# A change to a kernel

A Trainium2 kernel in raw Bass. Each change is traced through the code before it is run; then its result is given, and at the end why.

## The inputs

The reference program's inputs, by name, type and shape:

~~~text
x: float32 [3125, 256]
src: int32 [53125]
dst: int32 [53125]
L0_gnn_W1: float32 [256, 256]
L0_gnn_b1: float32 [256]
L0_gnn_W2: float32 [256, 256]
L0_gnn_b2: float32 [256]
L0_ffn_Wr: float32 [256, 8]
L0_ffn_br: float32 [8]
L0_ffn_ln_g: float32 [8, 256]
L0_ffn_ln_b: float32 [8, 256]
L0_ffn_W1: float32 [8, 256, 1024]
L0_ffn_b1: float32 [8, 1024]
L0_ffn_W2: float32 [8, 1024, 256]
L0_ffn_b2: float32 [8, 256]
L1_gnn_W: float32 [8, 256, 32]
L1_gnn_a: float32 [8, 160]
L1_ffn_gate_w: float32 [256, 16]
L1_ffn_gate_b: float32 [16]
L1_ffn_w1: float32 [16, 256, 512]
L1_ffn_b1: float32 [16, 512]
L1_ffn_w2: float32 [16, 512, 256]
L1_ffn_b2: float32 [16, 256]
L1_ffn_gamma: float32 [256]
L1_ffn_beta: float32 [256]
~~~

## The kernel

This version passes the check below. Parts that the changes do not touch are left out, as marked.

~~~python
import concourse.bass as bass
from concourse import mybir
from contextlib import ExitStack
F32 = mybir.dt.float32
BF16 = mybir.dt.bfloat16
FP16 = mybir.dt.float16
I32 = mybir.dt.int32
ALU = mybir.AluOpType
ACT = mybir.ActivationFunctionType
AX = mybir.AxisListType.X
P = 128
N, D, E = 3125, 256, 53125
KD = D // P
# ... lines 14 to 19 left out
HALF = 10
SLOTS = 2 * HALF
LENT = 16
PAIRS = SLOTS // 2
# ... lines 24 to 73 left out
    def sb(self, name, shape, dt=F32):
        return self.ctx.enter_context(self.nc.sbuf_tensor(f"{self.stage}_{name}", shape, dt))
    def ps(self, name, dt=F32):
        return self.ctx.enter_context(self.nc.psum_tensor(f"{self.stage}_{name}", [P, 512], dt))
# ... lines 78 to 87 left out
def per_tile(ap, inner):
    return ap.unsqueeze(2).to_broadcast([P, NT, inner])
def tile_of(x, t):
    return x[:, bass.ds(t, 1), :].rearrange("p t d -> p (t d)")
def idle_products(nc, c, bank, count):
    for _ in range(count):
        nc.tensor.matmul(bank[:, 0:4 * P].rearrange("p (r e) -> p r e", e=P), c["ones_b"][:, :], c["before_b"][:, :].unsqueeze(1).to_broadcast([P, 4, P]),
                         start=True, stop=True)
class Norm:
# ... lines 97 to 145 left out
    def write(self, nc, x, z, t):
        return nc.scalar.activation(tile_of(z, t), tile_of(x, t), ACT.Identity,
# ... lines 148 to 152 left out
def constants(nc, c):
    with Names(nc, "const") as m:
# ... lines 155 to 158 left out
        with nc.Block() as block:
# ... lines 160 to 184 left out
            def _(ve):
# ... lines 186 to 191 left out
                nc.vector.tensor_copy(c["before_b"][:, :], c["before"][:, :])
                nc.vector.tensor_copy(c["ones_b"][:, :], c["ones"][:, :]).then_inc(copied, 1)
                ve.wait_ge(copied, 1)
def sort_edges(nc, c, e, o, a, x, w, low_d):
# ... lines 196 to 201 left out
    with Names(nc, "sort") as m:
# ... lines 203 to 219 left out
        earlier = m.sb("earlier", [P, DEPTH, PIECE * P], FP16)
# ... lines 221 to 244 left out
        ps = [m.ps(f"ps{i}") for i in range(4)]
# ... lines 246 to 268 left out
        with nc.Block() as block:
# ... lines 270 to 298 left out
            def _(act):
# ... lines 300 to 305 left out
                def make(n, s):
# ... lines 307 to 311 left out
                    for j in range(first, PIECE):
                        last = nc.scalar.activation(same[:, s, j * P:(j + 1) * P], c["count_h"][:, 0:P], ACT.Abs, scale=-1.0,
# ... lines 314 to 349 left out
            def _(pe):
# ... lines 351 to 358 left out
                with pe.Fori(0, NP // DEPTH) as i:
                    for s in range(DEPTH):
# ... lines 361 to 366 left out
                        for j in range(PIECE):
                            last = nc.tensor.matmul(by_bin(ps[s][:, j * BINS:PIECE * BINS]), same[:, s, j * P:(j + 1) * P],
                                                    tiles[:, s, j * BINS:(j + 1) * BINS].unsqueeze(1).to_broadcast([P, PIECE - j, BINS]),
                                                    start=(j == 0), stop=(j == PIECE - 1))
                        last.then_inc(counted, 1)
                def square(n, s):
                    pe.wait_ge(lane_ready, n + 1)
                    for g, (lo, hi) in enumerate(GROUPS):
                        pe.wait_ge(earlier_ready, NG * n + g + 1)
                        pe.sem_inc(tick, 1)
                        nc.tensor.matmul(sq[g][:, 0:(hi - lo) * P].rearrange("p (c e) -> p c e", e=P), ident_h[:, :],
                                         later_h[:, :].unsqueeze(1).to_broadcast([P, hi - lo, P]), start=True, stop=False)
# ... lines 379 to 400 left out
                nc.tensor.matmul(ps_x[:, BINS:2 * BINS], c["before"][:, :], total[:, :], start=True, stop=True)
# ... lines 402 to 417 left out
            def _(ve):
# ... lines 419 to 422 left out
                nc.vector.tensor_scalar(later_h[:, :], c["before"][:, :], -1.0, None, ALU.add).then_inc(named, 1)
# ... lines 424 to 441 left out
                with ve.Fori(0, NP // DEPTH) as i:
                    for s in range(DEPTH):
                        n = DEPTH * i + s
                        mine = PIECE - LATER[s]
                        nc.vector.tensor_tensor(in_tile[:, bass.ds(n * PIECE, PIECE), :], tile_col[:, bass.ds(n * PIECE, PIECE)].unsqueeze(2).to_broadcast([P, PIECE, BINS]),
                                                c["count_h"][:, 0:BINS].unsqueeze(1).to_broadcast([P, PIECE, BINS]), ALU.is_equal).then_inc(tiled, 1)
                        ve.wait_ge(counted, n + 1)
                        nc.vector.tensor_tensor(same[:, s, 0:mine * P].rearrange("p (c e) -> p c e", e=P),
                                                low_col[:, bass.ds(n * PIECE, mine)].unsqueeze(2).to_broadcast([P, mine, P]),
                                                c["count_h"][:, 0:P].unsqueeze(1).to_broadcast([P, mine, P]), ALU.is_equal).then_inc(hot_ready, 1)
# ... lines 452 to 455 left out
                def blend(n, s):
                    nc.vector.tensor_copy(high[:, s, :], base_high[:, bass.ds(n, 1), :].rearrange("p n t -> p (n t)"))
                    nc.vector.tensor_tensor(by_bin(rest[:, s, :]), local[:, bass.ds(n, 1), 0:PIECE, :].rearrange("p n c t -> p (n c) t"),
                                            base_rest[:, bass.ds(n, 1), :].to_broadcast([P, PIECE, BINS]), ALU.add).then_inc(rest_ready, 1)
# ... lines 460 to 499 left out
                nc.vector.tensor_tensor(base[:, :, :], begun[:, :, 0:NP].rearrange("p t n -> p n t"),
                                        start[:, :].unsqueeze(1).to_broadcast([P, NP, BINS]), ALU.add)
# ... lines 502 to 560 left out
def place_edges(nc, c, e, o, w, x, y_d):
    dst_f, pos_q, pos_r = o["dst_f"], o["pos_q"], o["pos_r"]
    with Names(nc, "place") as m:
        nothing = m.sb("nothing", [P, QP], FP16)
# ... lines 565 to 580 left out
        with nc.Block() as block:
# ... lines 582 to 617 left out
            def _(act):
                def normalize(t, s):
                    nc.scalar.activation(z[:, s, :], tile_of(x, t), ACT.Identity,
# ... lines 621 to 630 left out
                def lanes(t, b, h, again=True, between=lambda: None):
# ... lines 632 to 635 left out
                    for s in range(first, first + LANES):
                        last = nc.scalar.activation(lane_hot[:, b * PLACES + s, :], c["count_h"][:, 0:P], ACT.Abs, scale=-1.0, bias=pos_r[:, bass.ds(PLACES * t + s, 1)])
# ... lines 638 to 665 left out
            def _(pe):
# ... lines 667 to 680 left out
                def project(t, s, n):
                    mine, other = out_ps[s][:, 0:D], out_ps[s][:, D:2 * D]
                    if n == 0:
# ... lines 684 to 686 left out
                        nc.tensor.matmul(mine, c["ones_b"][0:BIAS_ROWS, :], bias_rows[:, :], start=False, stop=False)
# ... lines 688 to 712 left out
class Gather:
    def __init__(self, m, width, parts=(HALF,), rows=None):
# ... lines 715 to 717 left out
        self.landed = [m.gather_sem(f"landed{p}") for p in range(PAIRS)]
        self.freed = m.sem("freed")
    def pool(self, nc, pool, e, table):
        starts = [h * HALF + sum(self.parts[:n]) for h in range(2) for n in range(len(self.parts))]
# ... lines 722 to 731 left out
def aggregate(nc, c, e, table, slot_d, acc, bring, lent):
    banks = HALF // 2
    BEFORE = PAIRS
    turns = Q // SLOTS
    with Names(nc, "sum0") as m:
        g = Gather(m, D, rows=[lent[0][:, s, :] if s < LENT else lent[1][:, s - LENT, :] for s in range(SLOTS)])
        pick = [lent[1][:, SLOTS - LENT + h * HALF * P // D:SLOTS - LENT + (h + 1) * HALF * P // D, :].rearrange("p r d -> p (r d)").rearrange("p (s q) -> p s q", q=P)
                for h in range(2)]
        ps = [m.ps(f"ps{i}") for i in range(banks)]
# ... lines 741 to 753 left out
        with nc.Block() as block:
            @block.sync
            def _(sp):
# ... lines 757 to 760 left out
                for n, part in enumerate(bring):
                    sp.wait_ge(summed, BEFORE + PAIRS * (n + 1))
# ... lines 763 to 771 left out
            def _(act):
                nc.scalar.activation(acc[:, :], c["ones"][:, 0:1].to_broadcast([P, NT * D]), ACT.Copy, scale=0.0).then_inc(cleared, 1)
                act.wait_ge(slots_ready, 1)
                with act.Fori(0, turns) as i:
                    for h in range(2):
                        act.wait_ge(summed, PAIRS * i + HALF // 2 * (h + 1))
                        act.sem_inc(tick, 1)
                        for s in range(HALF):
                            last = nc.scalar.activation(pick[h][:, s, :], c["count_f"][:, 0:P], ACT.Abs, scale=-1.0,
                                                        bias=e["slot_src"][:, bass.ds((2 * i + h) * HALF + s, 1)])
# ... lines 782 to 786 left out
            def _(pe):
# ... lines 788 to 799 left out
                with pe.Fori(0, turns) as i:
                    for s in range(SLOTS):
                        k, h = SLOTS * i + s, s // HALF
                        if s % HALF == 0:
# ... lines 804 to 809 left out
                        last = nc.tensor.matmul(ps[s // 2 % banks][:, s % 2 * D:(s % 2 + 1) * D], pick[h][:, s % HALF, :], g.rows[s], start=True, stop=True)
# ... lines 811 to 864 left out
def aggregate_saved(nc, c, e, acc, odd, weight, saved_d):
    banks = HALF // 2
# ... lines 867 to 869 left out
    with Names(nc, "sum1") as m:
# ... lines 871 to 873 left out
        ps = [m.ps(f"ps{i}") for i in range(banks)]
        landed = [m.sem(f"landed{p}") for p in range(PAIRS)]
        apart, pick_ready, chosen, scaled_ready, summed, added, joined, weighed, tick = (
            m.sem(n) for n in ("apart", "pick_ready", "chosen", "scaled_ready", "summed", "added", "joined", "weighed", "tick"))
        count_ps = m.ps("count_ps")
        sums = (acc, odd)
        with nc.Block() as block:
            @block.sync
            def _(sp):
                def load(i, p):
                    h = p // (PAIRS // 2)
                    mine = slice(2 * p % HALF * HROW, (2 * p % HALF + 2) * HROW)
                    sp.dma_start(rows_in[:, 2 * p:2 * p + 2, :].rearrange("p s w -> p (s w)"),
                                 saved_d[bass.ds(2 * i + h, 1), :, mine].rearrange("o p w -> p (o w)")).then_inc(landed[p], 16)
                for p in range(PAIRS):
                    load(0, p)
                with sp.Fori(1, turns) as i:
                    for p in range(PAIRS):
                        sp.wait_ge(scaled_ready, PAIRS * i - PAIRS + p + 1)
                        load(i, p)
            @block.gpsimd
            def _(pool):
                def scale(i, p):
                    nc.gpsimd.tensor_tensor(scaled[:, 2 * p:2 * p + 2, 0:D].rearrange("p s (h d) -> p s h d", d=HD),
                                            rows_in[:, 2 * p:2 * p + 2, 0:D].rearrange("p s (h d) -> p s h d", d=HD),
                                            weight[:, bass.ds((PAIRS * i + p) * 2 * HEADS, 2 * HEADS)].rearrange("p (s h) -> p s h", h=HEADS).unsqueeze(3).to_broadcast([P, 2, HEADS, HD]),
                                            ALU.mult).then_inc(scaled_ready, 1)
                for p in range(PAIRS):
                    pool.wait_ge(landed[p], 16)
                    scale(0, p)
                with pool.Fori(1, turns) as i:
                    for p in range(PAIRS):
# ... lines 906 to 910 left out
            def _(act):
                def choose(i, f):
                    n = 4 * i + f
                    for s in range(MINE):
                        last = nc.scalar.activation(pick[:, f, s, :], c["count_f"][:, 0:P], ACT.Abs, scale=-1.0,
# ... lines 916 to 931 left out
            def _(pe):
                with pe.Fori(0, turns) as i:
                    for s in range(SLOTS):
# ... lines 935 to 940 left out
                        if s % 2 == 0:
                            pe.wait_ge(scaled_ready, PAIRS * i + s // 2 + 1)
# ... lines 943 to 946 left out
            def _(ve):
# ... lines 948 to 974 left out
                nc.vector.tensor_tensor(acc[:, :], acc[:, :], odd[:, :], ALU.add).then_inc(joined, 1)
                ve.wait_ge(joined, 1)
def route(nc, layer, c, e, a, x, acc, r, w, gate, gate_bias, z_d, again, bring):
# ... lines 978 to 981 left out
    with Names(nc, f"route{tag}") as m:
# ... lines 983 to 1021 left out
        raw_ps, sum_ps = m.ps("raw_ps"), m.ps("sum_ps")
# ... lines 1023 to 1030 left out
        joined, shared, spots_known, divided = m.sem("joined"), m.sem("shared"), m.sem("spots_known"), m.sem("divided")
# ... lines 1032 to 1035 left out
        with nc.Block() as block:
# ... lines 1037 to 1047 left out
            def _(act):
# ... lines 1049 to 1064 left out
                for n, tiles in enumerate(groups):
                    for t in range(tiles.start, tiles.stop):
                        last = nc.scalar.activation(z[:, t, :], x[:, t, :], ACT.Identity, bias=z_shift[:, t:t + 1], scale=z_scale[:, t:t + 1])
# ... lines 1068 to 1075 left out
                for k in range(TOP):
                    for n, tiles in enumerate(groups[:SHARE]):
                        for t in range(tiles.start, tiles.stop):
                            last = nc.scalar.activation(lane_hot[:, k, t, :], c["count_f"][:, :], ACT.Abs, scale=-1.0, bias=pos_lane[:, k, t:t + 1])
# ... lines 1080 to 1083 left out
            def _(pe):
                def turn(n):
                    pe.wait_ge(joined, PAIRED[n][-1] + 1 if again else PAIRED[n][-1] // 5 + 1)
# ... lines 1087 to 1090 left out
                def multiply(n):
# ... lines 1092 to 1097 left out
                    idle_products(nc, c, total_ps[1], 1 if again else 2)
                idle_products(nc, c, total_ps[1], 8 if again else 28)
# ... lines 1100 to 1102 left out
                for j in range(KD):
                    last = nc.tensor.matmul(sum_ps[:, 0:EX], c["ones"][:, :], gate_w[:, j, :], start=(j == 0), stop=(j == KD - 1))
# ... lines 1105 to 1110 left out
                for k in range(TOP):
                    chosen = hot[:, k, :, :].rearrange("p t e -> p (t e)")
                    nc.tensor.matmul(before_ps[k][:, 0:NT * EX], c["before_b"][:, :], chosen, start=True, stop=True)
                    last = nc.tensor.matmul(total_ps[k][:, 0:NT * EX], c["ones_b"][:, :], chosen, start=True, stop=True)
# ... lines 1115 to 1131 left out
            def _(ve):
                if again:
                    for t in range(NT):
                        nc.vector.scalar_tensor_tensor(x[:, t, :], z[:, t, :], per[:, t:t + 1], x[:, t, :], ALU.mult, ALU.add).then_inc(joined, 1)
                    ve.wait_ge(joined, NT)
                    norm.over_tiles(ve, 0, norm.GROUP, lambda t: norm.count(nc, x, t))
                else:
# ... lines 1139 to 1141 left out
                    for n, tiles in enumerate(groups):
                        ve.wait_ge(shared, n + 1)
                        nc.vector.tensor_tensor(x[:, tiles, :], x[:, tiles, :], z[:, tiles, :], ALU.add).then_inc(joined, 1)
# ... lines 1145 to 1168 left out
                nc.vector.tensor_tensor(offset[:, :, :], norm.shift[:, :].unsqueeze(2).to_broadcast(shape), sum_ps[:, 0:EX].unsqueeze(1).to_broadcast(shape), ALU.mult)
# ... lines 1170 to 1173 left out
                nc.vector.tensor_tensor(offset[:, :, :], offset[:, :, :], gate_b[:, :].unsqueeze(1).to_broadcast(shape), ALU.add)
                ve.wait_ge(product, len(PAIRED))
                nc.vector.tensor_tensor(logits[:, :, :], raw_ps[:, 0:NT * EX].rearrange("p (t e) -> p t e", e=EX),
                                        norm.scale[:, :].unsqueeze(2).to_broadcast(shape), ALU.mult)
# ... lines 1178 to 1181 left out
                for k in range(TOP):
# ... lines 1183 to 1185 left out
                    nc.vector.tensor_tensor(taken[:, :, :], logits[:, :, :], best[:, k, :].unsqueeze(2).to_broadcast(shape), ALU.is_equal)
                    ve.drain()
                    nc.vector.tensor_tensor(taken[:, :, :], taken[:, :, :], rank[:, :].unsqueeze(1).to_broadcast(shape), ALU.mult)
# ... lines 1189 to 1191 left out
                    nc.vector.tensor_tensor(mine, rank[:, :].unsqueeze(1).to_broadcast(shape), first[:, :].unsqueeze(2).to_broadcast(shape), ALU.is_equal)
# ... lines 1193 to 1196 left out
                    nc.vector.tensor_tensor(mine, mine, valid[:, :].unsqueeze(2).to_broadcast(shape), ALU.mult)
# ... lines 1198 to 1227 left out
                nc.vector.tensor_tensor(prior, prior, base[:, :].unsqueeze(1).to_broadcast(flat), ALU.add)
# ... lines 1229 to 1243 left out
                for k in range(TOP):
                    wide = [P, NT, NB]
                    lower, upper = block_hot[:, k, :, 0:NB], block_hot[:, k, :, NB:2 * NB]
                    nc.vector.tensor_tensor(lower, pos_block[:, k, :].unsqueeze(2).to_broadcast(wide),
                                            c["count_f"][:, 0:NB].unsqueeze(1).to_broadcast(wide), ALU.is_equal)
                    ve.drain()
                    nc.vector.tensor_tensor(upper, lower, c["count_f"][:, 0:NT].unsqueeze(2).to_broadcast(wide), ALU.mult)
                    ve.drain()
                    nc.vector.tensor_scalar(lower, lower, lane_code[:, k:k + 1], None, ALU.mult).then_inc(block_ready, 1)
                    for tiles in groups[SHARE:]:
                        mine = [P, 5, P]
                        nc.vector.tensor_tensor(lane_hot[:, k, tiles, :], pos_lane[:, k, tiles].unsqueeze(2).to_broadcast(mine),
                                                c["count_f"][:, :].unsqueeze(1).to_broadcast(mine), ALU.is_equal).then_inc(lanes_behind, 1)
# ... lines 1257 to 1275 left out
            def _(pool):
# ... lines 1277 to 1280 left out
                if not again:
                    pool.wait_ge(divided, 1)
                    for tiles in groups:
                        mine = z[:, tiles, :].rearrange("p t (h d) -> p t h d", d=HD)
                        nc.gpsimd.tensor_tensor(mine, mine, per[:, tiles, :].unsqueeze(3).to_broadcast([P, 5, HEADS, HD]), ALU.mult).then_inc(shared, 1)
# ... lines 1286 to 1288 left out
def experts(nc, layer, c, a, acc, r, w, z_d, ys_d, ending):
# ... lines 1290 to 1294 left out
    with Names(nc, f"experts{tag}") as m:
# ... lines 1296 to 1316 left out
        last = ending(m)
        with nc.Block() as block:
# ... lines 1319 to 1356 left out
            def _(pe):
# ... lines 1358 to 1386 left out
                idle_products(nc, c, out_ps[1], 12)
# ... lines 1388 to 1516 left out
class ToHeads:
# ... lines 1518 to 1545 left out
    def vector(self, ve, bank):
# ... lines 1547 to 1560 left out
        for j in range(2):
            nc.vector.tensor_tensor(self.scaled[:, j, :, :], self.raw, ends[:, j, :].unsqueeze(1).to_broadcast([P, KD, D]), ALU.mult)
# ... lines 1563 to 1570 left out
class Finish:
# ... lines 1572 to 1595 left out
    def scalar(self, act):
        nc, x, z, norm = self.nc, self.x, self.z, self.norm
        nc.scalar.activation(norm.root[:, 0:1], self.c["ones"][:, 0:1], ACT.Sqrt)
        def again(n):
            for t in range(self.groups[n].start, self.groups[n].stop):
                op = nc.scalar.activation(z[:, t, :], x[:, t, :], ACT.Identity, bias=self.r["z_shift"][:, t:t + 1], scale=self.r["z_scale"][:, t:t + 1])
# ... lines 1602 to 1609 left out
        for tiles in self.groups:
            for t in range(tiles.start, tiles.stop):
                op = nc.scalar.activation(z[:, t, :], z[:, t, :], ACT.Identity, bias=norm.shift[:, t:t + 1], scale=norm.scale[:, t:t + 1])
            op.then_inc(self.normed, 1)
    def vector(self, ve, bank):
        nc, x, z = self.nc, self.x, self.z
        def raised(n):
            ve.wait_ge(self.z_ready, n + 1)
            tiles = self.groups[n]
            nc.vector.tensor_tensor(x[:, tiles, :], x[:, tiles, :], self.affine[:, 1, :].unsqueeze(1).to_broadcast([P, self.GROUP, D]), ALU.add)
# ... lines 1620 to 1628 left out
        for n, tiles in enumerate(self.groups):
            ve.wait_ge(self.normed, n + 1)
            nc.vector.tensor_tensor(z[:, tiles, :], z[:, tiles, :], self.affine[:, 0, :].unsqueeze(1).to_broadcast([P, self.GROUP, D]), ALU.mult)
            ve.drain()
            nc.vector.tensor_tensor(x[:, tiles, :], x[:, tiles, :], z[:, tiles, :], ALU.add).then_inc(self.total, 1)
def heads(nc, x, split, h_d, h):
    G = 5
    RING = 4
    w, half, norm = h["w"], h["ends"][:, 2, :].unsqueeze(1).to_broadcast([P, G, D]), h["norm"]
    with Names(nc, "heads") as m:
# ... lines 1639 to 1651 left out
        with nc.Block() as block:
# ... lines 1653 to 1666 left out
            def _(act):
                def bring(t):
                    if t >= RING:
                        act.wait_ge(turn_done, t - RING + 1)
                    nc.scalar.activation(staged[:, t % RING, :], x[:, t, :], ACT.Identity, bias=norm.shift[:, t:t + 1],
# ... lines 1672 to 1676 left out
                    nc.scalar.activation(turned[:, t % 2, :], turn_ps[t % 2][:, 0:D], ACT.Copy).then_inc(copied, 1)
                def keep(t):
                    act.wait_ge(product, t + 1)
                    nc.scalar.activation(row[:, t, :], out_ps[t % 2][:, 0:WIDTH], ACT.Copy).then_inc(kept, 1)
                def square_of(n):
                    act.wait_ge(kept, groups[n].stop)
                    if n:
                        act.wait_ge(weighed, n)
                    nc.scalar.activation(work[:, 0, :, :], row[:, groups[n], 0:D], ACT.Square).then_inc(squared, 1)
                def round_off(n, part):
                    act.wait_ge(left, 2 * n + part)
                    nc.scalar.activation(split[:, groups[n], part, 0:D], rest[:, part - 1, :, :], ACT.Copy).then_inc(rounded, 1)
                bring(1)
                bring(3)
                copy(0)
                for t in range(NT):
                    if t + 1 < NT:
                        copy(t + 1)
                    keep(t)
                    if t % 2 and t + RING < NT:
                        bring(t + RING)
                    n, k = t // G - 1, t % G
                    if n >= 0 and k == 0:
                        square_of(n)
                    if n >= 0 and k == 2:
                        round_off(n, 1)
                    if n >= 0 and k == 4:
                        round_off(n, 2)
                square_of(len(groups) - 1)
                for part in (1, 2):
                    round_off(len(groups) - 1, part)
            @block.tensor
            def _(pe):
                def turn(t):
                    pe.wait_ge(brought[t % 2], t // 2 + 1)
                    if t >= 2:
                        pe.wait_ge(copied, t - 1)
                    for j in range(KD):
                        op = nc.tensor.transpose(turn_ps[t % 2][:, j * P:(j + 1) * P], staged[:, t % RING, j * P:(j + 1) * P], h["ident"])
                    op.then_inc(turn_done, 1)
                def multiply(t):
                    pe.wait_ge(copied, t + 1)
                    if t >= 2:
                        pe.wait_ge(kept, t - 1)
                    for j in range(KD):
                        op = nc.tensor.matmul(out_ps[t % 2][:, 0:WIDTH], turned[:, t % 2, j * P:(j + 1) * P], w[:, j, :],
                                              start=(j == 0), stop=(j == KD - 1))
                    op.then_inc(product, 1)
                turn(0)
                for t in range(NT):
                    if t + 1 < NT:
                        turn(t + 1)
                    multiply(t)
            @block.vector
            def _(ve):
                for n, tiles in enumerate(groups):
                    mine = row[:, tiles, 0:D]
                    ve.wait_ge(kept, tiles.stop)
                    nc.vector.tensor_copy(split[:, tiles, 0, 0:D], mine)
                    ve.drain()
                    if n >= 1:
                        ve.wait_ge(rounded, 2 * n - 1)
                    nc.vector.tensor_tensor(rest[:, 0, :, :], mine, split[:, tiles, 0, 0:D], ALU.subtract).then_inc(left, 1)
                    ve.wait_ge(squared, n + 1)
                    nc.vector.tensor_tensor(work[:, 1, :, :], work[:, 0, :, :], half, ALU.mult).then_inc(weighed, 1)
                    ve.drain()
                    ve.wait_ge(rounded, 2 * n + 1)
                    nc.vector.tensor_tensor(rest[:, 1, :, :], rest[:, 0, :, :], split[:, tiles, 1, 0:D], ALU.subtract).then_inc(left, 1)
                    nc.vector.tensor_reduce(square[:, tiles, :], work[:, 1, :, :].rearrange("p t (h d) -> p t h d", d=HD), AX, ALU.add)
                    ve.drain()
                    nc.vector.tensor_tensor(row[:, tiles, D:HROW], row[:, tiles, D:HROW], square[:, tiles, :], ALU.add).then_inc(row_ready, 1)
                nc.vector.scalar_tensor_tensor(term[:, 0, :, :], row[:, :, HROW:WIDTH], -1.0, square[:, :, :], ALU.mult, ALU.subtract)
                ve.drain()
                for part in range(3):
                    nc.vector.tensor_copy(split[:, :, part, D:HROW], term[:, part, :, :])
                    ve.drain()
                    if part < 2:
                        nc.vector.tensor_tensor(term[:, part + 1, :, :], term[:, part, :, :], split[:, :, part, D:HROW], ALU.subtract)
                        ve.drain()
                ve.wait_ge(rounded, 2 * len(groups))
# ... lines 1757 to 1762 stand in the diff
        g = Gather(m, HROW, parts=(EARLY, HALF - EARLY))
# ... lines 1764 to 1770 stand in the diff
        centre = m.sb("centre", [P, 1])
# ... lines 1772 to 1778 stand in the diff
        minus_ready, staged, diffed, absed, sized, joined, reduced, kept, tick = (
            m.sem(n) for n in ("minus_ready", "staged", "diffed", "absed", "sized", "joined", "reduced", "kept", "tick"))
        centred, spread_out, nodes_turned, named = m.sem("centred"), m.sem("spread_out"), m.sem("nodes_turned"), m.sem("named")
        nodes = e["slot_node"][:, :].rearrange("p (g b) -> p b g", g=GROUPS)
# ... lines 1783 to 1793 stand in the diff
                def spread(half, f):
                    sp.dma_start(lanes[:, f, :], slot_d[bass.ds(half * HALF, HALF), :].rearrange("c e -> (c e)").partition_broadcast(P)).then_inc(lanes_in[f], 16)
                def save(i, f):
                    for p in range(f * HP, (f + 1) * HP):
                        mine = slice(2 * p % HALF * HROW, (2 * p % HALF + 2) * HROW)
                        sp.wait_ge(g.landed[p], 32 * i + 32)
                        sp.dma_start(saved_d[bass.ds(2 * i + f, 1), :, mine].rearrange("o p w -> p (o w)"),
                                     g.rows[:, 2 * p:2 * p + 2, :].rearrange("p s w -> p (s w)")).then_inc(saved[f][2 * p % HALF >= EARLY], 16)
                spread(0, 0)
                with sp.Fori(0, turns - 1) as i:
                    for f in range(2):
                        sp.wait_ge(minus_ready, 2 * i + f + 2)
                        spread(2 * i + f + 1, 1 - f)
                        save(i, f)
                sp.wait_ge(minus_ready, 2 * turns)
                spread(2 * turns - 1, 1)
                for f in range(2):
                    save(turns - 1, f)
                for f in range(2):
                    sp.wait_ge(saved[f][0], 16 * EARLY // 2 * turns)
                    sp.wait_ge(saved[f][1], 16 * (HALF - EARLY) // 2 * turns)
            @block.gpsimd
            def _(pool):
                g.pool(nc, pool, e, h_d)
            @block.tensor
            def _(pe):
                def differ(i, p):
                    if p % HP == 0:
                        pe.wait_ge(minus_ready, 2 + 2 * i + p // HP + 1)
                    pe.wait_ge(g.landed[p], 32 * i + 32)
                    pe.wait_ge(staged, PAIRS * i + p + 1)
                    pe.wait_ge(joined, PAIRS * i + p + 1)
                    pe.sem_inc(tick, 1)
# ... lines 1827 to 1833 stand in the diff
                                                        start=False, stop=(part == PARTS - 1))
                    last.then_inc(diffed, 1)
# ... lines 1836 to 1842 stand in the diff
                        out = sum_ps[half][:, s % HALF * WP:(s % HALF + 1) * WP]
# ... lines 1844 to 1851 stand in the diff
                        pe.wait_ge(named, n - HP + 1)
                    for i in range(IN):
# ... lines 1854 to 1860 stand in the diff
                for i in range(turns - 1):
                    for p in range(PAIRS):
                        differ(*((i, p + lead) if p + lead < PAIRS else (i + 1, p + lead - PAIRS)))
                        reduce(i, p)
                for p in range(PAIRS):
                    if p + lead < PAIRS:
                        differ(turns - 1, p + lead)
                    reduce(turns - 1, p, last_turn=True)
            @block.scalar
            def _(act):
                act.wait_ge(centred, 1)
                for n in range(NB):
                    if n >= HP:
                        act.wait_ge(nodes_turned, n - HP + 1)
                    nc.scalar.activation(by_block(n).rearrange("p (b h g) -> p b h g", h=HEADS, g=GROUPS),
                                         nodes[:, n * IN:(n + 1) * IN, :].unsqueeze(2).to_broadcast([P, IN, HEADS, GROUPS]), ACT.Copy).then_inc(spread_out, 1)
                    if n >= 1:
                        act.wait_ge(nodes_turned, n)
                        nc.scalar.activation(node_t[:, (n - 1) * 512:n * 512], diff_ps[(n - 1) % HP][:, :], ACT.Identity, bias=centre[:, 0:1]).then_inc(named, 1)
                act.wait_ge(nodes_turned, NB)
                nc.scalar.activation(node_t[:, (NB - 1) * 512:], diff_ps[(NB - 1) % HP][:, :], ACT.Identity, bias=centre[:, 0:1]).then_inc(named, 1)
                act.sem_inc(absed, HP)
                def release(i, f, part):
                    first, last = (0, EARLY) if part == 0 else (EARLY, HALF)
                    act.wait_ge(kept, 2 * i + f + 1)
                    act.wait_ge(saved[f][part], 16 * (last - first) // 2 * (i + 1))
                    act.sem_inc(tick, 1)
                    nc.scalar.activation(ends[:, f, first:last, :], g.rows[:, f * HALF + first:f * HALF + last, D:HROW], ACT.Copy).then_inc(g.freed, 1)
                def turn(i, begun):
                    for p in range(PAIRS):
# ... lines 1891 to 1897 stand in the diff
                        if p % HP == 1 and (f == 1 or begun):
                            release(i if f else i - 1, 1 - f, 1)
# ... lines 1900 to 1906 stand in the diff
                for i in range(1, turns):
                    turn(i, True)
                release(turns - 1, 1, 1)
            @block.vector
            def _(ve):
                def keep(half, f):
                    ve.wait_ge(reduced, PAIRS + half * HP + HP)
                    nc.vector.tensor_reduce(total[:, :, :], sum_ps[f][:, 0:HALF * WP].rearrange("p (s k h) -> p s h k", h=HEADS, k=PARTS), AX, ALU.add)
                    ve.drain()
                    ve.wait_ge(g.freed, 4 + 2 * half + 2)
                    nc.vector.tensor_tensor(total[:, :, :], total[:, :, :], ends[:, f, :, :], ALU.add).then_inc(kept, 1)
                    ve.drain()
                    nc.vector.scalar_tensor_tensor(by_chunk[:, bass.ds(half * HALF, HALF), :],
                                                   total[:, :, :], SLOPE, total[:, :, :], ALU.mult, ALU.max)
                def choose(i, f):
                    ve.wait_ge(lanes_in[f], 16 * i + 16)
                    nc.vector.tensor_scalar(minus[:, f, :], lanes[:, f, :], c["lane_f"][:, 0:1], -1.0, ALU.is_equal, ALU.mult).then_inc(minus_ready, 1)
                def stage(i, p, tiles):
                    ve.wait_ge(reduced, PAIRS * i + p + 1)
                    for j in range(2):
                        last = nc.vector.tensor_copy(node[:, p, j, :, :].rearrange("p k d -> p (k d)"),
                                                     split[:, bass.ds(tiles[2 * (p % HP) + j], 1), :, :].rearrange("p t k d -> p (t k d)"))
# ... lines 1929 to 1940 stand in the diff
                    ahead = {1: (0,), 2: (1, 2), 3: (3,), 4: (4,)}
                    for p in range(HP):
                        multiply(i, f * HP + p)
                        if p == 1:
                            if not (first and f == 0):
                                keep(2 * i + f - 1, other)
                            if more:
                                choose(nxt, other)
                                if f == 0:
                                    tiles = tiles_of(nc, nc.vector.engine, e, SLOTS * i + HALF // ALIGNED * ALIGNED, HALF + HALF % ALIGNED)[HALF % ALIGNED:]
                                else:
                                    tiles = tiles_of(nc, nc.vector.engine, e, SLOTS * (i + 1), HALF)
                        if more:
                            for q in ahead.get(p, ()):
                                stage(nxt, other * HP + q, tiles)
                        join(i, f * HP + p)
                nc.vector.memset(centre[:, :], -float((P + 1) * BINS // 2)).then_inc(centred, 1)
                nc.vector.memset(by_chunk[:, Q:, :], 0.0)
# ... lines 1959 to 1965 stand in the diff
                    stage(0, p, tiles)
                ve.wait_ge(named, NB)
                nc.vector.tensor_tensor(change[:, 1:W], node_t[:, 1:W], node_t[:, 0:W - 1], ALU.not_equal)
                nc.vector.memset(change[:, 0:W + 1:W], NEG)
                ve.drain()
                nc.vector.tensor_scalar(change[:, 1:W], change[:, 1:W], NEG, None, ALU.mult)
                for f in range(2):
                    half(0, f, first=True)
                for i in range(1, turns - 1):
                    for f in range(2):
                        half(i, f)
                for f in range(2):
                    half(turns - 1, f, last=True)
                keep(2 * turns - 1, 1)
                ve.drain().then_inc(tick, 1)
def edge_softmax(nc, c, e, score, weight, sums, node_t, change):
    W = QP * HEADS
    NB = W // 512
    IN = 512 // P
    with Names(nc, "softmax") as m:
        forth = m.sb("forth", [P, W])
        top = m.sb("top", [P, W])
        begun = m.sb("begun", [P, W], BF16)
        ended = m.sb("ended", [P, W], BF16)
        edge = m.sb("edge", [P, 2])
        node = m.sb("node", [1, 2, HEADS, GROUPS])
        joins = m.sb("joins", [1, HEADS, GROUPS + 1])
        whole = m.sb("whole", [1, HEADS, GROUPS])
        goes = m.sb("goes", [1, 2, HEADS, GROUPS])
        run = m.sb("run", [1, 2, HEADS, GROUPS])
        carry = m.sb("carry", [1, 2, HEADS, GROUPS])
        carried = m.sb("carried", [P, 2])
        ps = [m.ps(f"ps{s}") for s in range(NB)]
        row_ps = m.ps("row_ps")
        moved, named, rowed, forward, backward, taken, carry_ready, column_done, topped, returned, freed, bounded, exped, cleared = (
            m.sem(n) for n in ("moved", "named", "rowed", "forward", "backward", "taken", "carry_ready", "column_done", "topped", "returned", "freed",
                               "bounded", "exped", "cleared"))
        rows = score[:, :].rearrange("p (r b) -> p b r", r=P)
        weights = weight[:, :].rearrange("p (g b h) -> p b h g", g=GROUPS, h=HEADS)
        def block(n):
            return slice(n * 512, (n + 1) * 512)
        def flat(row):
            return row.rearrange("o h g -> o (h g)")
        rows_ps = [row_ps[0:1, k * P:(k + 1) * P] for k in range(4)]
        with nc.Block() as whole_block:
            @whole_block.tensor
            def _(pe):
                for n in range(NB):
                    for i in range(IN):
                        last = nc.tensor.transpose(ps[n][:, i * P:(i + 1) * P], rows[:, n * IN + i, :], c["ident"][:, :])
                    last.then_inc(moved, 1)
                pe.wait_ge(named, 1)
                for k in range(2):
                    last = nc.tensor.matmul(rows_ps[k], edge[:, k:k + 1], c["ident"][:, :], start=True, stop=True)
                last.then_inc(rowed, 1)
                pe.wait_ge(forward, 1)
                nc.tensor.matmul(rows_ps[2], forth[:, W - 1:W], c["ident"][:, :], start=True, stop=True).then_inc(rowed, 1)
                pe.wait_ge(backward, 1)
                nc.tensor.matmul(rows_ps[3], top[:, 0:1], c["ident"][:, :], start=True, stop=True).then_inc(rowed, 1)
                pe.wait_ge(carry_ready, 1)
                for k in range(2):
                    last = nc.tensor.matmul(row_ps[:, k:k + 1], flat(carry[0:1, k, :, :]), c["ones"][0:1, 0:1], start=True, stop=True)
                last.then_inc(column_done, 1)
                for n in range(NB):
                    pe.wait_ge(topped, n + 1)
                    for i in range(IN):
                        last = nc.tensor.transpose(ps[n][:, i * P:(i + 1) * P], top[:, (n * IN + i) * P:(n * IN + i + 1) * P], c["ident"][:, :])
                    last.then_inc(returned, 1)
            @whole_block.scalar
            def _(act):
                for part in sums:
                    nc.scalar.activation(part[:, :], c["ones"][:, 0:1].to_broadcast([P, NT * HROW]), ACT.Copy, scale=0.0).then_inc(cleared, 1)
                act.wait_ge(cleared, len(sums))
                for n in range(NB):
                    act.wait_ge(bounded, n + 1)
                    mine = slice(n * IN, (n + 1) * IN)
                    nc.scalar.activation(weights[:, mine], rows[:, mine, :].rearrange("p b (h g) -> p b h g", g=GROUPS), ACT.Exp).then_inc(exped, 1)
            @whole_block.vector
            def _(ve):
                nc.vector.tensor_copy(edge[:, 0:1], node_t[:, 0:1])
# ... lines 2046 to 2088 left out
                lead = 2
                for n in range(NB + lead):
                    if n < NB:
                        raise_top(n)
                    if n >= lead:
                        bound(n - lead)
# ... lines 2095 to 2126 left out
def build(nc, a, out):
    with Names.whole, Names(nc, "all") as keep:
        def dram(name, shape, dt=F32):
            return nc.dram_tensor(name, shape, dt, kind="Internal").ap()
        sb = keep.sb
        c = dict(ident=sb("ident", [P, P]), before=sb("before", [P, P]), ones=sb("ones", [P, P]), before_b=sb("before_b", [P, P], BF16), ones_b=sb("ones_b", [P, P], BF16),
# ... lines 2133 to 2149 left out
        with Names(nc, "sums") as s:
# ... lines 2151 to 2155 left out
            with Names(nc, "gnn1") as m:
                score = m.sb("score", [P, QP * HEADS])
                h_d = dram("h_gnn1", [NR, HROW])
                saved_d = dram("saved_gnn1", [Q // HALF, P, HALF * HROW])
# ... lines 2160 to 2191 left out
~~~

## The check

Each version is built for the chip and then run in the instruction-level simulator with its race detector on. The run must end, and the outputs must be finite and agree with the reference within bounds. A version can fail by a data race, a semaphore race, a deadlock, NaN or inf, wrong values, a read of memory that it has not written, or a refusal by the build. The simulator fills memory that was never written with NaN and refuses most reads of bytes that still belong to an earlier tile.

## Change 1, to the kernel above

~~~diff
--- before.py
+++ after.py
@@ -1757,6 +1757,7 @@
 def scores(nc, c, e, split, h_d, saved_d, slot_d, coef, score, node_t, change):
     turns = Q // SLOTS
     HP = HALF // 2
+    DEEP = 6
     PARTS = 3
     WP = PARTS * HEADS
     with Names(nc, "scores") as m:
@@ -1764,7 +1765,7 @@
         lanes = m.sb("lanes", [P, 2, HALF * P], FP16)
         minus = m.sb("minus", [P, 2, HALF * P], BF16)
         node = m.sb("node", [P, PAIRS, 2, PARTS, HROW], BF16)
-        size = m.sb("size", [P, HP, 2, KD, P])
+        size = m.sb("size", [P, DEEP, 2, KD, P])
         joint = m.sb("joint", [P, HP, 2, P])
         ends = m.sb("ends", [P, 2, HALF, HEADS])
         total = m.sb("total", [P, HALF, HEADS])
@@ -1772,7 +1773,7 @@
         W = QP * HEADS
         NB = W // 512
         IN = 512 // P
-        diff_ps = [m.ps(f"diff_ps{s}") for s in range(HP)]
+        diff_ps = [m.ps(f"diff_ps{s}") for s in range(DEEP)]
         sum_ps = [m.ps(f"sum_ps{s}") for s in range(2)]
         lanes_in = [m.sem(f"lanes_in{s}") for s in range(2)]
         saved = [[m.sem(f"saved{s}{part}") for part in range(2)] for s in range(2)]
@@ -1783,11 +1784,12 @@
         by_chunk = score[:, :].rearrange("p (h q) -> p q h", h=HEADS)
         def by_block(n):
             return size[:, n % HP, :, :, :].rearrange("p j f e -> p (j f e)")
-        def halves(p):
-            return diff_ps[p % HP][:, :].rearrange("p (j f e) -> p j f e", j=2, f=KD)
+        def deep(i, p):
+            return (PAIRS * i + p) % DEEP
+        def halves(i, p):
+            return diff_ps[deep(i, p)][:, :].rearrange("p (j f e) -> p j f e", j=2, f=KD)
         def chunk(row, f):
             return row[:, f:D:KD]
-        idle_ps = m.ps("idle_ps")
         with nc.Block() as block:
             @block.sync
             def _(sp):
@@ -1827,7 +1829,7 @@
                     for j in range(2):
                         s = 2 * p + j
                         for f in range(KD):
-                            out = diff_ps[p % HP][:, (KD * j + f) * P:(KD * j + f + 1) * P]
+                            out = diff_ps[deep(i, p)][:, (KD * j + f) * P:(KD * j + f + 1) * P]
                             nc.tensor.matmul(out, chunk(g.rows[:, s, :], f), c["ident"][:, :], start=True, stop=False, is_transpose=True)
                             for part in range(PARTS):
                                 last = nc.tensor.matmul(out, chunk(node[:, p, j, part, :], f), minus[:, s // HALF, s % HALF * P:(s % HALF + 1) * P],
@@ -1836,7 +1838,10 @@
                 def reduce(i, p, last_turn=False):
                     if p % HP == 0:
                         pe.wait_ge(kept, 2 * i + p // HP + 1)
-                    pe.wait_ge(joined, HP + PAIRS * i + p + 1)
+                    if not last_turn:
+                        nc.tensor.matmul(sum_ps[p // HP][:, HALF * WP:HALF * WP + 2 * P].rearrange("p (r e) -> p r e", e=P), c["ones_b"][:, :],
+                                         c["before_b"][:, :].unsqueeze(1).to_broadcast([P, 2, P]), start=True, stop=True)
+                    pe.wait_ge(joined, DEEP + PAIRS * i + p + 1)
                     pe.sem_inc(tick, 1)
                     for j in range(2):
                         s, half = 2 * p + j, p // HP
@@ -1844,8 +1849,6 @@
                         nc.tensor.matmul(out, minus[:, half, s % HALF * P:(s % HALF + 1) * P], node[:, p, j, :, D:HROW], start=True, stop=False)
                         last = nc.tensor.matmul(out, joint[:, p % HP, j, :], c["by_head"][:, :], start=False, stop=True)
                     last.then_inc(reduced, 1)
-                    if not last_turn:
-                        idle_products(nc, c, idle_ps, 1)
                 for n in range(NB):
                     pe.wait_ge(spread_out, n + 1)
                     if n >= HP:
@@ -1854,7 +1857,7 @@
                         last = nc.tensor.transpose(diff_ps[n % HP][:, i * P:(i + 1) * P], by_block(n)[:, i * P:(i + 1) * P], c["ident"][:, :])
                     last.then_inc(nodes_turned, 1)
                 pe.wait_ge(named, NB)
-                lead = 3
+                lead = 4
                 pe.sem_inc(reduced, PAIRS)
                 for p in range(lead):
                     differ(0, p)
@@ -1891,7 +1894,7 @@
                         act.wait_ge(diffed, PAIRS * i + p + 1)
                         act.wait_ge(joined, PAIRS * i + p + 1)
                         act.sem_inc(tick, 1)
-                        nc.scalar.activation(size[:, p % HP, :, :, :].rearrange("p j f e -> p (j f e)"), diff_ps[p % HP][:, :], ACT.Abs).then_inc(absed, 1)
+                        nc.scalar.activation(size[:, deep(i, p), :, :, :].rearrange("p j f e -> p (j f e)"), diff_ps[deep(i, p)][:, :], ACT.Abs).then_inc(absed, 1)
                         f = p // HP
                         if p % HP == 3:
                             release(i, f, 0)
@@ -1900,7 +1903,7 @@
                         act.wait_ge(absed, HP + PAIRS * i + p + 1)
                         act.sem_inc(tick, 1)
                         for f in range(KD):
-                            last = nc.scalar.activation(halves(p)[:, :, f, :], size[:, p % HP, :, f, :], ACT.Identity,
+                            last = nc.scalar.activation(halves(i, p)[:, :, f, :], size[:, deep(i, p), :, f, :], ACT.Identity,
                                                         bias=coef[:, 0, f:f + 1], scale=coef[:, 1, f:f + 1])
                         last.then_inc(sized, 1)
                 turn(0, False)
@@ -1929,12 +1932,12 @@
                     last.then_inc(staged, 1)
                 def multiply(i, p):
                     ve.wait_ge(sized, PAIRS * i + p + 1)
-                    nc.vector.tensor_tensor(size[:, p % HP, :, 0, :], size[:, p % HP, :, 0, :], halves(p)[:, :, 0, :], ALU.mult)
-                    nc.vector.tensor_tensor(halves(p)[:, :, 1, :], size[:, p % HP, :, 1, :], halves(p)[:, :, 1, :], ALU.mult)
+                    nc.vector.tensor_tensor(size[:, deep(i, p), :, 0, :], size[:, deep(i, p), :, 0, :], halves(i, p)[:, :, 0, :], ALU.mult)
+                    nc.vector.tensor_tensor(halves(i, p)[:, :, 1, :], size[:, deep(i, p), :, 1, :], halves(i, p)[:, :, 1, :], ALU.mult)
                 def join(i, p):
                     ve.drain()
                     ve.wait_ge(reduced, PAIRS - HP + PAIRS * i + p + 1)
-                    nc.vector.tensor_tensor(joint[:, p % HP, :, :], size[:, p % HP, :, 0, :], halves(p)[:, :, 1, :], ALU.add).then_inc(joined, 1)
+                    nc.vector.tensor_tensor(joint[:, p % HP, :, :], size[:, deep(i, p), :, 0, :], halves(i, p)[:, :, 1, :], ALU.add).then_inc(joined, 1)
                 def half(i, f, first=False, last=False):
                     more = not (last and f)
                     nxt, other = i + f, 1 - f
@@ -1959,7 +1962,7 @@
                 ve.sem_inc(g.freed, 4)
                 ve.sem_inc(kept, 2)
                 ve.sem_inc(minus_ready, 2)
-                ve.sem_inc(joined, HP)
+                ve.sem_inc(joined, DEEP)
                 tiles = tiles_of(nc, nc.vector.engine, e, 0, HALF)
                 choose(0, 0)
                 for p in range(HP):
~~~

### Trace

1. Hunks in order.
- `DEEP = 6` is added beside `HP = 5` and `PAIRS = 10`.
- `size` goes from 5 to 6 slots, and `diff_ps` from 5 to 6 banks.
- `deep(i, p)` is added, `halves` takes `(i, p)`, and `idle_ps` goes.
- `differ` writes bank `deep(i, p)`.
- `reduce` gains a filler matmul into `sum_ps[p // HP]` after the `kept` wait, its `joined` wait rises by `DEEP` instead of `HP`, and the old trailing filler goes.
- `lead` goes from 3 to 4.
- The ScalarE `Abs` and `Identity`, and the VectorE `multiply` and `join`, are re-indexed by `deep`.
- The preset of `joined` becomes 6.

2. Is the space there? PSUM held 5 + 2 + 1 = 8 banks and now holds 6 + 2 = 8, which is all of them. A `size` slot is 2 * 2 * 128 * 4 = 2048 bytes, so SBUF grows by 2 KiB per partition. The resident tensors stand in lines left out, so the total cannot be formed.

3. Is `deep` a Python integer everywhere? PE runs `for i in range(turns - 1)`, ScalarE runs `for i in range(1, turns)`, and VectorE runs `for i in range(1, turns - 1)`, plus literal first and last trips. Only the sync queue uses `Fori`, and `save` does not call `deep`. All indices are static. In `Identity` the inner `f` shadows nothing that `deep` reads.

4. Do all users agree on the slot? Let n = 10i + p. The slot is n % 6 in `differ`, `Abs`, `Identity`, `multiply` and `join`. Trip n=0 uses slot 0, n=5 slot 5, n=6 slot 0, n=10 (i=1, p=0) slot 4, n=16 slot 4. VectorE passes `f * HP + p`, the full pair number, so n=16 is given as (1, 6). `joint` stays on p % 5, the same in `join` and `reduce`.

5. Reuse of a bank by PE. `differ` waits `joined >= n + 1`. With preset 6, that means n - 5 real joins, so join(n-6) is complete. The previous holder of slot n % 6 is n-6, and its last reader is `join`, which reads `halves(i, p)[:, :, 1, :]` and carries the increment. For n=5 the wait is 6, met by the preset, and bank 5 has no earlier holder. For n=6 the wait is 7, so join(0) is done. The in-place `multiply` writes stand before `ve.drain()` in `join`, so the same count covers them.

6. Reuse of `size`. `Abs` also waits `joined >= n + 1`, hence join(n-6), the last reader of that slot. `Identity` waits `absed >= HP + n + 1` against an unchanged preset `act.sem_inc(absed, HP)`, so it still means Abs(n). `multiply` waits `sized >= n + 1`, so ScalarE has left the bank before VectorE enters it.

7. `reduce` waits `joined >= 6 + n + 1`, exactly join(n). `join` waits `reduced >= 5 + n + 1` over a preset of 10, so reduce(n-5) is complete, the previous holder of `joint[n % 5]`. The two depths are now different, and each has its own constant.

8. Does the prologue fit? It uses `n % HP` for both `diff_ps` and `by_block`, inside the six slots. PE passes `pe.wait_ge(named, NB)` before `differ(0, 0)`, so ScalarE has finished reading the banks. ScalarE waited for `nodes_turned` at NB, so the transposes have read every `size` slot before Abs(0). Slot 5 is first written by Abs(5), and bank 5 by a `start=True` transpose, before any read.

9. Can `lead = 4` deadlock? PE order is differ 0 to 3, then differ(n+4), reduce(n). For half H, differ(5H+5+q) comes before reduce(5H+1+q). Its staging happens on VectorE after multiply(5H+1), +2, +2, +3, +4 for q = 0 to 4, and before the join of that trip.
- Start: differ(5) comes before reduce(1). It needs `choose(1, 1)` and stage of pair 5, both after multiply(1) and before join(1). multiply(1) needs only differ(1). join(0) needs nothing from PE. It proceeds.
- differ(8) comes before reduce(4): the stage follows multiply(3), and join(2) needs no real reduce.
- Middle: differ(10) comes before reduce(6). It needs `choose(2, 0)`, after `keep(0, 0)`, which needs reduce(4), already issued. stage(10) needs reduce(0). It proceeds.
- Last turn: pairs 0 to 3 come from `(i + 1, p + lead - PAIRS)`, and 4 to 9 from `if p + lead < PAIRS`. Each is differed once.

10. Gathered rows at the new lead. differ(10) to differ(14) need gathers whose slots are freed by releases of half 0: part 0 after Abs(3), part 1 after Abs(6) and before Identity(6). Those need differ(6), `kept >= 1` (preset 2), and `saved`. Save of half 0 needs `minus_ready >= 2`, the preset. `keep(0, 0)` needs `g.freed >= 6`, which is the preset 4 plus these two releases, and multiply(6) comes after them. Nothing here waits for reduce(6). The pool's own waits are in lines left out, but the release positions on ScalarE do not move.

11. Are `minus` and `node` still safe with PE further ahead? `choose(H+1)` follows `keep(H-1)`, which waited for every reduce of half H-1, and PE orders those after their differs. stage(m) waits for reduce(m-10). Both close by completed reduces, regardless of lead.

12. The filler's width: columns `HALF * WP` to `HALF * WP + 256`, with HALF * WP = 30 * HEADS. HEADS is left out. `edge_softmax` allocates `NB` banks plus `row_ps`, so NB is at most 7 and QP * HEADS at most 3584. Q chunks of 128 must hold 53125 edges, so QP is at least 416 and HEADS at most 8. The end is then at most 240 + 256 = 496, within 512 and inside one bank. Operands are bf16 SBUF constants as in `idle_products`.

13. Does `start=True` in the filler destroy sums? The Trainium skill on PSUM says such a matmul clears the written bits of the whole bank in the quadrants written, but not the data. Each sum in `reduce` is `start=True` followed at once by `start=False, stop=True` on the same `out`. The filler stands before both, after the previous pair has closed. No open sum loses its bit, and finished columns keep their data.

14. Can the filler collide with `keep`, which reads the same bank? By the skill's PSUM page, disjoint columns would still collide. At p=0 of half H the filler stands after `kept >= H + 1`; with preset 2, H=2 needs keep(0), whose increment follows the `tensor_reduce` and a drain. The fillers of p=1 to 4 are behind it in PE order. On the other side, the last filler of the half comes before reduce(5H+4), whose `reduced` increment is what `keep` waits for, and matmuls complete in program order. During keep(H-1), PE fills the other bank: its fillers in bank (H-1) % 2 would be those of half H+1, held by `kept >= H + 2`, which is keep(H-1) itself. Had the filler stayed after the last increment, this would fail; its new place prevents it.

15. The old filler's removal takes no wait with it, and no printed use of `idle_ps` remains. `last_turn` still gates the filler.

16. Weighing: no fault was found. The riskiest new access is the filler into `sum_ps`, closed by `pe.wait_ge(kept, 2 * i + p // HP + 1)` in front and `last.then_inc(reduced, 1)` behind. The six-deep ring is closed by `ve.sem_inc(joined, DEEP)`. What remains is the 2 KiB of SBUF that cannot be summed. The forecast is a pass.

Verdict before the run: it passes the check (chance of passing: 88 in 100).

### Result

The version passed the check. It also gave the right result on a Trainium2 chip.

## Why change 1 passed

A near version failed with a data race:

~~~text
PsumBankConflict: PSUM bank conflict (core 0): DVE READ(scores_sum_ps0) and the earlier PE WRITE(scores_sum_ps0) both use PSUM bank 6, partitions 0-31, and nothing orders them: the earlier instruction is PE instruction #5257 and engine DVE is only synchronized with PE instructions through #5256.
Prior Instruction I-15085 :  PE Matmult out=[dt.float32@scores_sum_ps0_set+240:[[512, 128], [1, 256]]] in=[dt.bfloat16@all_before_b_set:[[128, 128], [0, 2], [1, 128]], dt.bfloat16@all_ones_b_set:[[128, 128], [1, 128]]] start_tensor_calc=True stop_tensor_calc=True tile_size=(128, 128) tile_position=(0, 0) 
[cut]
~~~

From that version to this one:

~~~diff
--- before.py
+++ after.py
@@ -1839,4 +1839,7 @@
                     if p % HP == 0:
                         pe.wait_ge(kept, 2 * i + p // HP + 1)
+                    if not last_turn:
+                        nc.tensor.matmul(sum_ps[p // HP][:, HALF * WP:HALF * WP + 2 * P].rearrange("p (r e) -> p r e", e=P), c["ones_b"][:, :],
+                                         c["before_b"][:, :].unsqueeze(1).to_broadcast([P, 2, P]), start=True, stop=True)
                     pe.wait_ge(joined, DEEP + PAIRS * i + p + 1)
                     pe.sem_inc(tick, 1)
@@ -1847,7 +1850,4 @@
                         last = nc.tensor.matmul(out, joint[:, p % HP, j, :], c["by_head"][:, :], start=False, stop=True)
                     last.then_inc(reduced, 1)
-                    if not last_turn:
-                        nc.tensor.matmul(sum_ps[p // HP][:, HALF * WP:HALF * WP + 2 * P].rearrange("p (r e) -> p r e", e=P), c["ones_b"][:, :],
-                                         c["before_b"][:, :].unsqueeze(1).to_broadcast([P, 2, P]), start=True, stop=True)
                 for n in range(NB):
                     pe.wait_ge(spread_out, n + 1)
~~~

The riskiest place is the filler matmul, which now writes a sum bank that VectorE also reads. `keep` waits for `reduced` and then reads `sum_ps[f]`. In this version the filler stands ahead of the pair's real matmuls, and `last.then_inc(reduced, 1)` comes after them on the same in-order PE queue. The increment that admits `keep` therefore covers the filler. On the other side, `pe.wait_ge(kept, 2 * i + p // HP + 1)` holds the next fillers of that bank until its previous `keep` has read it.

The near version issued the same matmul after `last.then_inc(reduced, 1)`. Its message says that DVE is synchronized only through #5256, while the write to `scores_sum_ps0` at +240 is #5257. That is the filler behind the increment, likely the one after a half's last pair, since `keep` waits for that pair. The PSUM page and the message agree that the conflict is per bank and quadrant, so separate columns do not help.

The deeper ring holds by `ve.sem_inc(joined, DEEP)`. A wait for n + 1 then means that join(n-6), the last reader of slot n % 6, is done.

The trace in hindsight. The forecast was right. Step 14 decided it: it ordered the filler on both sides and said that a place after the last increment would fail, which the near version's message shows.

Step 9 has two wrong calls. "It needs `choose(1, 1)`": with `nxt, other = i + f, 1 - f`, half(0, 0) calls choose(0, 1). "It needs `choose(2, 0)`": half(0, 1) calls choose(1, 0). The positions it gives hold, so the absence of a deadlock stands.

Step 12 bounded HEADS from left-out definitions. The message's +240 and 256 columns agree with HALF * WP = 240, HEADS = 8 and an end at 496. Step 2 left the SBUF total open, and the successful build settles it. Step 10 rested on unseen pool waits; the run ended.

To carry over. When a filler matmul is moved into a PSUM bank that another engine reads, check that it is issued before the increment that admits the reader and after the wait for that bank's previous reader. Disjoint columns of the bank do not make it safe.
